# Graph attention layer followed by an edge-filter convolution layer over nodes

A Trainium2 kernel in raw Bass, and a series of changes to it. Each change is traced through the code, then its result is given.

The kernel runs in phases (`prepare_edges`, `prepare_nodes`, `attention_edges`, `finish_attention`, `convolution_edges`, `finish`), each a block of per-engine programs whose buffers and semaphores are released when its `ExitStack` closes. Edges are processed in 270 units of 768, six units to a turn and 45 turns to a pass; the number of passes is read from `h.passes`. In the edge phases the sync engine loads index slots `idx[s]`, Pool gathers node rows into three `xg` slots, the tensor and scalar engines form exponentials, filters and sums, and the vector engine merges each unit into a 32-node window of `acc` (and of `state` for attention, with a running maximum). Node phases walk seven groups of 896 nodes. Within a phase, order between engines, and between most dependent instructions on one engine, comes from semaphores, which the loops compare with a running unit or group count.

## The inputs

The reference program's inputs, by name, type and shape:

~~~text
x: float32 [6250, 128]
src: int32 [206250]
dst: int32 [206250]
edge_attr_50: float32 [206250, 50]
edge_type_3: int32 [206250]
node_type_3: int32 [6250]
L0_gnn_emb_table: float32 [3, 128]
L0_gnn_W: float32 [3, 128, 128]
L0_gnn_att_src: float32 [3, 128]
L0_gnn_att_dst: float32 [3, 128]
L0_gnn_bias: float32 [3, 128]
L1_gnn_fW1: float32 [50, 128]
L1_gnn_fb1: float32 [128]
L1_gnn_fW2: float32 [128, 128]
L1_gnn_fb2: float32 [128]
L1_gnn_dW: float32 [128, 128]
L1_gnn_db: float32 [128]
L1_gnn_uW1: float32 [128, 128]
L1_gnn_ub1: float32 [128]
L1_gnn_uW2: float32 [128, 128]
L1_gnn_ub2: float32 [128]
~~~

## The kernel

This version passes the check below. Parts that the changes do not touch are left out, as marked.

~~~python
import numpy as np
import concourse.bass as bass
from concourse import mybir
from contextlib import ExitStack
N, D, NT, RBF = 6250, 128, 3, 50
E = 206250
P = 128
CH = 6
UE = CH * P
SL = 6
NU = -(-E // (UE * SL)) * SL
TURNS = NU // SL
EP = NU * UE
W = 32
KEYS = NT * W
G = 7
TILES = -(-N // P)
GROUPS = TILES // G
GN = G * P
NP = TILES * P
NW = NP + W
PASSES = NP // W
ROW = 132
TQ = NU // 3
SLOPE = 0.2
EPS = 1e-5
BIG = 1e30
# ... lines 28 to 30 left out
ALU, ACT, AX = mybir.AluOpType, mybir.ActivationFunctionType, mybir.AxisListType
def gather(eng, out, table, idx, done):
    eng.indirect_dma_start(out=out, out_offset=None, in_=table[:, :],
                           in_offset=bass.IndirectOffsetOnAxis(ap=idx, axis=0)).then_inc(done, 16)
class Held:
    def __init__(self, nc, ctx):
        sb = lambda name, shape, dt=fp32: ctx.enter_context(nc.sbuf_tensor(name, shape, dt))
# ... lines 38 to 68 left out
def prepare_edges(nc, h, a):
    with ExitStack() as ctx:
        dst_i = ctx.enter_context(nc.sbuf_tensor("dst_i", [P, NU, CH], i32))
        typ_i = ctx.enter_context(nc.sbuf_tensor("typ_i", [P, NU, CH], i32))
        lim = ctx.enter_context(nc.sbuf_tensor("lim", [P, 2, NU], fp32))
        col = ctx.enter_context(nc.sbuf_tensor("col", [P, 2, 3], fp32))
        span = ctx.enter_context(nc.sbuf_tensor("span", [P, NU], fp32))
        top = ctx.enter_context(nc.sbuf_tensor("top", [P, 1], fp32))
        ps_t = [ctx.enter_context(nc.psum_tensor(f"ps_t{k}", [P, 512], fp32)) for k in range(2)]
        ps_b = [ctx.enter_context(nc.psum_tensor(f"ps_b{k}", [P, 512], fp32)) for k in range(2)]
        sem = lambda name: ctx.enter_context(nc.semaphore("pe_" + name))
        cst_in, dst_in, typ_in = sem("cst_in"), sem("dst_in"), sem("typ_in")
        lims, turned, cols, spread, steps = sem("lims"), sem("turned"), sem("cols"), sem("spread"), sem("steps")
        block = ctx.enter_context(nc.Block())
        @block.sync
        def _(sp):
            sp.dma_start(h.cst[:, :], a["cst"][:, :]).then_inc(cst_in, 16)
            sp.dma_start(dst_i[:, :, :], a["dst"][:, :, :]).then_inc(dst_in, 16)
            sp.dma_start(typ_i[:, :, :], a["edge_type_3"][:, :, :]).then_inc(typ_in, 16)
        @block.vector
        def _(dve):
            nc.vector.memset(h.sweep[:, :], 0.0)
            dve.wait_ge(dst_in, 16)
            nc.vector.tensor_reduce(out=lim[:, 0, :], in_=dst_i[:, :, :], op=ALU.min, axis=AX.X)
            nc.vector.tensor_reduce(out=lim[:, 1, :], in_=dst_i[:, :, :], op=ALU.max, axis=AX.X).then_inc(lims, 1)
            nc.vector.tensor_copy(h.dst[:, :, :], dst_i[:, :, :])
            dve.wait_ge(typ_in, 16)
            nc.vector.tensor_copy(h.typ[:, :, :], typ_i[:, :, :])
            dve.wait_ge(turned, 1)
            for k, op in enumerate((ALU.min, ALU.max)):
                nc.vector.tensor_reduce(out=col[0:TQ, k, :], in_=ps_t[k][0:TQ, 0:3 * P].rearrange("u (q p) -> u q p", q=3),
                                        op=op, axis=AX.X).then_inc(cols, 1)
            dve.wait_ge(spread, 1)
            nc.vector.tensor_copy(h.ubase[:, :], ps_b[0][:, 0:NU]).then_inc(steps, 1)
            dve.wait_ge(steps, 1)
            nc.vector.tensor_tensor(span[:, :], ps_b[1][:, 0:NU], h.ubase[:, :], ALU.subtract).then_inc(steps, 1)
            dve.wait_ge(steps, 2)
            nc.vector.tensor_reduce(out=top[:, :], in_=span[:, :], op=ALU.max, axis=AX.X).then_inc(steps, 1)
            dve.wait_ge(steps, 3)
            nc.vector.tensor_scalar(h.wide[:, :], top[:, :], W - 0.5, None, ALU.is_gt).then_inc(steps, 1)
            dve.wait_ge(steps, 4)
            nc.vector.tensor_scalar(h.narrow[:, :], h.wide[:, :], -1.0, 1.0, ALU.mult, ALU.add)
            nc.vector.tensor_scalar(h.passes[:, :], h.wide[:, :], PASSES - 1.0, 1.0, ALU.mult, ALU.add)
        @block.tensor
        def _(pe):
            pe.wait_ge(cst_in, 16)
            pe.wait_ge(lims, 1)
            for k in range(2):
                for q in range(3):
                    last = nc.tensor.transpose(ps_t[k][0:TQ, q * P:(q + 1) * P], lim[:, k, q * TQ:(q + 1) * TQ], h.ident)
            last.then_inc(turned, 1)
            pe.wait_ge(cols, 2)
            for k in range(2):
                for q in range(3):
                    last = nc.tensor.matmul(ps_b[k][:, q * TQ:(q + 1) * TQ],
                                            col[0:TQ, k, q:q + 1].to_broadcast([TQ, P]), h.ident[0:TQ, 0:TQ],
                                            start=True, stop=True)
            last.then_inc(spread, 1)
def prepare_nodes(nc, h, a, acc, state, table):
    with ExitStack() as ctx:
        sb = lambda name, shape, dt=fp32: ctx.enter_context(nc.sbuf_tensor("pn_" + name, shape, dt))
        pb = lambda name: ctx.enter_context(nc.psum_tensor("pn_" + name, [P, 1024], fp32))
        sem = lambda name: ctx.enter_context(nc.semaphore("pn_" + name))
# ... lines 132 to 143 left out
        ps_s = ctx.enter_context(nc.psum_tensor("ps_s", [P, 512], fp32))
# ... lines 145 to 153 left out
        def _(sp):
            sp.sem_inc(rows_free, 1)
            sp.dma_start(wt[:, :, :], a["w_t"][:, :, :]).then_inc(w_in, 16)
            sp.dma_start(att[:, :], a["att"][:, :]).then_inc(att_in, 16)
            sp.dma_start(emb[:, :], a["L0_gnn_emb_table"][:, :]).then_inc(emb_in, 16)
            sp.dma_start(x[:, :, :], a["x"][0, :, :, :]).then_inc(x_in, 16)
            sp.dma_start(nt_i[:, :], a["node_type_3"][0:1, 0:GN].to_broadcast([3, GN])).then_inc(nt_in, 16)
            with sp.Fori(0, GROUPS - 1) as g:
                sp.wait_ge(x_used, g + 1)
                sp.dma_start(x[:, :, :], a["x"][bass.ds(g + 1, 1), :, :, :].rearrange("o p t f -> (o p) t f")).then_inc(x_in, 16)
                sp.wait_ge(onehot, g + 1)
                sp.dma_start(nt_i[:, :], a["node_type_3"][0:1, bass.ds((g + 1) * GN, GN)].to_broadcast([3, GN])).then_inc(nt_in, 16)
                sp.wait_ge(feat, g + 1)
                sp.wait_ge(as_ok, g + 1)
                sp.dma_start(table[bass.ds(g * GN, GN), :].rearrange("(t p) r -> p t r", p=P), rows[:, :, :]).then_inc(out_done, 16)
                sp.wait_ge(out_done, 16 * g + 16)
                sp.sem_inc(rows_free, 1)
            sp.wait_ge(feat, GROUPS)
            sp.wait_ge(as_ok, GROUPS)
            sp.dma_start(table[(GROUPS - 1) * GN:GROUPS * GN, :].rearrange("(t p) r -> p t r", p=P), rows[:, :, :]).then_inc(out_done, 16)
            sp.wait_ge(out_done, 16 * GROUPS)
        @block.gpsimd
        def _(pool):
            pool.sem_inc(acc_ok, 1)
            pool.iota(kind_i[:, :], pattern=[[0, 1]], base=0, channel_multiplier=1).then_inc(prep, 1)
            pool.wait_ge(prep, 1)
            pool.tensor_copy(kind[:, :], kind_i[:, :]).then_inc(prep, 1)
            for k, (part, value) in enumerate(((state[64:P, :, :], 1.0), (state[0:64, :, NP:NW], 0.0), (acc[:, :, NP:NW], 0.0))):
                pool.wait_ge(prep, k + 2)
                pool.memset(part, value).then_inc(prep, 1)
            pool.wait_ge(prep, 5)
            with pool.Fori(0, GROUPS) as g:
                pool.wait_ge(xt_ok, g + 1)
                for t in range(NT):
                    last = pool.tensor_copy(acc[:, t, bass.ds(g * GN, GN)], xt[:, :])
                last.then_inc(acc_ok, 1)
        @block.tensor
        def _(pe):
            pe.wait_ge(w_in, 16)
            pe.wait_ge(att_in, 16)
            for t in range(NT):
                for k in range(2):
                    c = k * NT + t
                    last = nc.tensor.matmul(ps_s[:, c:c + 1], wt[:, t, :], att[:, c:c + 1], start=True, stop=True)
            last.then_inc(sc_ps, 1)
            pe.wait_ge(emb_in, 16)
            pe.wait_ge(sc_ok, 2)
            with pe.Fori(0, GROUPS) as g:
                pe.wait_ge(onehot, g + 1)
                for t in range(G):
                    last = nc.tensor.matmul(ps_e[:, t * P:(t + 1) * P], nt1h[:, t * P:(t + 1) * P], emb[:, :], start=True, stop=True)
                last.then_inc(emb_ok, 1)
                pe.wait_ge(feat, g + 1)
                for t in range(G):
                    last = nc.tensor.transpose(ps_x[:, t * P:(t + 1) * P], rows[:, t, 0:D], h.ident)
                last.then_inc(xt_ps, 1)
                pe.wait_ge(xt_ok, g + 1)
                for t in range(G):
                    last = nc.tensor.matmul(ps_s[:, 8 + NT * t:8 + NT * t + NT], xt[:, t * P:(t + 1) * P], score[:, 0:NT], start=True, stop=True)
                last.then_inc(as_ps, 1)
                for t in range(NT):
                    pe.wait_ge(row_out, g * NT + t + 1)
                    for k in range(2):
                        last = nc.tensor.matmul(ps_r[0:96, k * 512:k * 512 + GN // 2], rows_w[:, t, :],
                                                xt[:, k * GN // 2:(k + 1) * GN // 2], start=True, stop=True)
                    last.then_inc(row_ps, 1)
        @block.scalar
        def _(act):
            act.wait_ge(epsilon, 1)
            act.sem_inc(row_out, 1)
            with act.Fori(0, GROUPS) as g:
                act.wait_ge(n_var, g + 1)
                nc.scalar.activation(dev[:, :], var[:, :], ACT.Sqrt, bias=eps[:, :], scale=1.0 / D).then_inc(n_dev, 1)
                for t in range(NT):
                    act.wait_ge(row_ps, g * NT + t + 1)
                    nc.scalar.copy(state[0:64, t, bass.ds(g * GN, GN)].rearrange("p (k n) -> p k n", k=2),
                                   ps_r[0:64, :].rearrange("p (k n) -> p k n", k=2)[:, :, 0:GN // 2]).then_inc(row_out, 1)
        @block.vector
        def _(dve):
# ... lines 233 to 242 left out
            with dve.Fori(0, GROUPS) as g:
# ... lines 244 to 251 left out
                dve.wait_ge(x_used, g + 1)
                nc.vector.tensor_tensor(sq[:, :, :], xc[:, :, :], xc[:, :, :], ALU.mult).then_inc(n_sq, 1)
                dve.wait_ge(n_sq, g + 1)
                nc.vector.tensor_reduce(out=var[:, :], in_=sq[:, :, :], op=ALU.add, axis=AX.X).then_inc(n_var, 1)
                dve.wait_ge(n_dev, g + 1)
                nc.vector.reciprocal(inv[:, :], dev[:, :]).then_inc(n_inv, 1)
                dve.wait_ge(n_inv, g + 1)
                nc.vector.tensor_tensor(xc[:, :, :], xc[:, :, :], inv[:, :].unsqueeze(2).to_broadcast([P, G, D]), ALU.mult).then_inc(n_nrm, 1)
                dve.wait_ge(n_nrm, g + 1)
                dve.wait_ge(emb_ok, g + 1)
# ... lines 262 to 271 left out
                nc.vector.scalar_tensor_tensor(out=state[32:64, :, bass.ds(g * GN, GN)], in0=state[32:64, :, bass.ds(g * GN, GN)],
                                               scalar=SLOPE, in1=state[32:64, :, bass.ds(g * GN, GN)],
                                               op0=ALU.mult, op1=ALU.max).then_inc(m_ok, 1)
STEPS = 8
def start_pass(nc, dve, h, r, steps, key_ready, begun, rel, with_type):
# ... lines 277 to 294 left out
    assert done[0] == STEPS
    nc.vector.tensor_scalar(h.key[:, :, :], rel, -1.0, None, ALU.add).then_inc(key_ready, 1)
    dve.wait_ge(key_ready, r + 1)
    dve.sem_inc(begun, 1)
def pass_count(eng, h):
    return eng.value_load(h.passes[0:1, 0:1], min_val=1, max_val=PASSES)
def bases(nc, engine, h, first, count):
    return nc.values_load_multi_w_load_instructions(h.base_i[0:1, bass.ds(first, count)], engines=[engine],
                                                    min_val=0, max_val=N)[1]
def turns(eng, body):
    body(0, True)
    with eng.Fori(1, TURNS) as i:
        body(i, False)
def load_indices(sp, a, h, idx, idx_in, gathered, landed, also=lambda r, i, s: None):
    for s in range(SL):
        sp.dma_start(idx[s][:, :], a["src"][s, :, :]).then_inc(idx_in[s], 16)
    passes = pass_count(sp, h)
    with sp.Fori(0, passes) as r:
        with sp.Fori(0, TURNS - 1) as i:
            for s in range(SL):
                also(r, i, s)
                sp.wait_ge(gathered[s % XS], GI * (PER * (r * TURNS + i) + s // XS + 1))
                sp.dma_start(idx[s][:, :], a["src"][bass.ds((i + 1) * SL + s, 1), :, :].rearrange("o p c -> (o p) c")).then_inc(idx_in[s], 16)
        for s in range(SL):
            also(r, TURNS - 1, s)
            sp.wait_ge(gathered[s % XS], GI * (PER * (r * TURNS + TURNS - 1) + s // XS + 1))
            sp.dma_start(idx[s][:, :], a["src"][s, :, :]).then_inc(idx_in[s], 16)
    for s in range(SL):
        sp.wait_ge(idx_in[s], 16 * (passes * TURNS + 1))
    sp.sem_inc(landed, 1)
def gather_units(pool, h, table, xg, width, idx, idx_in, gathered, xg_free, pool_turn):
    with pool.Fori(0, pass_count(pool, h)) as r:
        with pool.Fori(0, TURNS) as i:
            for s in range(SL):
                pool.wait_ge(idx_in[s], 16 * (r * TURNS + i + 1))
                pool.wait_ge(xg_free, (r * TURNS + i) * SL + s + 1)
                pool.sem_inc(pool_turn, 1)
                for c in range(CH):
                    gather(pool, xg[:, s % XS, c, 0:width], table, idx[s][:, c:c + 1], gathered[s % XS])
XS = 3
PER = SL // XS
GI = 16 * CH
def attention_edges(nc, h, a, acc, state, table):
    with ExitStack() as ctx:
        sb = lambda name, shape, dt=fp32: ctx.enter_context(nc.sbuf_tensor("ae_" + name, shape, dt))
        pb = lambda name: ctx.enter_context(nc.psum_tensor("ae_" + name, [P, 512], fp32))
        sem = lambda name: ctx.enter_context(nc.semaphore("ae_" + name))
# ... lines 342 to 348 left out
        z, lift, drop, gap = (sb(k, [64, KEYS]) for k in ("z", "lift", "drop", "gap"))
        e = sb("e", [P, 2, 2, CH * KEYS])
        e1, e2 = (e[:, k, :, :].rearrange("p b (c k) -> p b c k", c=CH) for k in range(2))
        wgt = e2
        rescale = sb("rescale", [P, 2, KEYS])
        rel = e[:, :, :, :].rearrange("p a b k -> p (a b k)")[:, 0:NU * CH].rearrange("p (u c) -> p u c", c=CH)
        ps_t, ps_z = pb("ps_t"), pb("ps_z")
        ps_c, ps_a, ps_d = ([pb(f"ps_{k}{b}") for b in range(2)] for k in "cad")
        idx_in = [sem(f"idx_in{s}") for s in range(SL)]
        sem_landed = sem("landed")
        gathered = [sem(f"gathered{s}") for s in range(XS)]
        xg_free, pool_turn, steps, key_ready, begun, gap_zero = (sem(k) for k in ("xg_free", "pool_turn", "steps", "key_ready", "begun", "gap_zero"))
        (s_oh, s_pick, s_score, s_off, s_masked, s_high, s_turned, s_highk, s_z, s_zc, s_lift, s_drop, s_gap, s_max,
         s_c, s_e, s_x, s_wgt, s_sum, s_scaled, s_dscaled, s_acc, s_den) = (sem("s_" + k) for k in (
             "oh pick score off masked high turned highk z zc lift drop gap max c e x wgt sum scaled dscaled acc den").split())
        block = ctx.enter_context(nc.Block())
        def kv(ap):
            return ap.rearrange("p (t n) -> p t n", t=NT)
        @block.sync
        def _(sp):
            load_indices(sp, a, h, idx, idx_in, gathered, sem_landed)
        @block.gpsimd
        def _(pool):
            gather_units(pool, h, table, xg, ROW, idx, idx_in, gathered, xg_free, pool_turn)
        @block.scalar
        def _(act):
            with act.Fori(0, pass_count(act, h)) as r:
                def turn(i, first):
                    for s in range(SL):
                        n, b = (r * TURNS + i) * SL + s + 1, s % 2
                        act.wait_ge(s_c, n)
                        nc.scalar.activation(rescale[:, b, :], ps_c[b][:, 2 * KEYS:3 * KEYS], ACT.Exp)
                        if not (first and s < 2):
                            act.wait_ge(s_sum, n - 2)
                        for c in range(CH):
                            nc.scalar.activation(e1[:, b, c, :], ps_c[b][:, 0:KEYS], ACT.Exp, bias=sc1[:, b, c:c + 1])
                            last = nc.scalar.activation(e2[:, b, c, :], ps_c[b][:, KEYS:2 * KEYS], ACT.Exp, bias=sc2[:, b, c:c + 1])
                        last.then_inc(s_e, 1)
                turns(act, turn)
        @block.tensor
        def _(pe):
            pe.sem_inc(xg_free, XS)
            pe.wait_ge(gap_zero, 1)
            with pe.Fori(0, pass_count(pe, h)) as r:
                def sums(n, s):
                    b = s % 2
                    pe.wait_ge(s_wgt, n)
                    for c in range(CH):
                        last = nc.tensor.matmul(ps_a[b][:, 0:KEYS], xg[:, s % XS, c, 0:D], wgt[:, b, c, :], start=(c == 0), stop=(c == CH - 1))
                    last.then_inc(xg_free, 1)
                    for c in range(CH):
                        last = nc.tensor.matmul(ps_d[b][:, 0:KEYS], h.ones, wgt[:, b, c, :], start=(c == 0), stop=(c == CH - 1))
                    last.then_inc(s_sum, 1)
                def turn(i, first):
                    base = bases(nc, mybir.EngineType.PE, h, i * SL, SL)
                    for s in range(SL):
                        n, b = (r * TURNS + i) * SL + s + 1, s % 2
                        pe.wait_ge(s_high, n)
                        nc.tensor.transpose(ps_t[0:KEYS, 0:P], high[:, :], h.ident).then_inc(s_turned, 1)
                        pe.wait_ge(s_highk, n)
                        nc.tensor.matmul(ps_z[:, 0:KEYS], high_k[:, :].to_broadcast([KEYS, P]), h.ident[0:KEYS, 0:KEYS], start=True, stop=False)
                        nc.tensor.matmul(kv(ps_z[:, 0:KEYS]), h.ones[0:1, :], state[0:1, :, bass.ds(base[s], W)], start=False, stop=True).then_inc(s_z, 1)
                        pe.wait_ge(s_max, n)
                        nc.tensor.matmul(ps_c[b][:, 2 * KEYS:3 * KEYS], h.sel_gap[0:64, :], gap[:, :], start=True, stop=True)
                        nc.tensor.matmul(kv(ps_c[b][:, 0:KEYS]), h.sel_pos[0:64, :], state[0:64, :, bass.ds(base[s], W)], start=True, stop=True)
                        nc.tensor.matmul(kv(ps_c[b][:, KEYS:2 * KEYS]), h.sel_neg[0:64, :], state[0:64, :, bass.ds(base[s], W)], start=True, stop=True).then_inc(s_c, 1)
                        if not (first and s < 1):
                            sums(n - 1, (s - 1) % SL)
                pe.wait_ge(key_ready, r + 1)
                pe.sem_inc(begun, 1)
                turns(pe, turn)
                sums((r + 1) * NU, SL - 1)
        @block.vector
        def _(dve):
            nc.vector.memset(gap[:, :], 0.0).then_inc(gap_zero, 1)
            with dve.Fori(0, pass_count(dve, h)) as r:
                def merge_scale(n, s, base, fresh):
                    b = s % 2
                    win = bass.ds(base, W)
                    dve.wait_ge(s_sum, n)
                    if not fresh:
                        dve.wait_ge(s_acc, n - 1)
                        dve.wait_ge(s_den, n - 1)
                    nc.vector.tensor_tensor(acc[:, :, win], acc[:, :, win], kv(rescale[:, b, :]), ALU.mult).then_inc(s_scaled, 1)
                    nc.vector.tensor_tensor(state[64:65, :, win], state[64:65, :, win], kv(rescale[64:65, b, :]), ALU.mult).then_inc(s_dscaled, 1)
                def merge_add(n, s, base):
                    b = s % 2
                    win = bass.ds(base, W)
                    dve.wait_ge(s_scaled, n)
                    nc.vector.tensor_tensor(acc[:, :, win], acc[:, :, win], kv(ps_a[b][:, 0:KEYS]), ALU.add).then_inc(s_acc, 1)
                    dve.wait_ge(s_dscaled, n)
                    nc.vector.tensor_tensor(state[64:65, :, win], state[64:65, :, win], kv(ps_d[b][64:65, 0:KEYS]), ALU.add).then_inc(s_den, 1)
                def larger(n, s):
                    b = s % 2
# ... lines 443 to 449 left out
                def turn(i, first):
                    back = 0 if first else 2
                    base = bases(nc, mybir.EngineType.DVE, h, i * SL - back, SL + back)
                    for s in range(SL):
# ... lines 454 to 460 left out
                        nc.vector.tensor_tensor(oh3[:, :, :], types.unsqueeze(2).to_broadcast([P, CH, NT]),
                                                h.iota[:, 0:NT].unsqueeze(1).to_broadcast([P, CH, NT]), ALU.is_equal).then_inc(s_oh, 1)
                        nc.vector.tensor_tensor(off[:, b, :, :], h.iota.unsqueeze(1).to_broadcast([P, CH, KEYS]),
                                                keys.unsqueeze(2).to_broadcast([P, CH, KEYS]), ALU.not_equal).then_inc(s_off, 1)
                        dve.wait_ge(s_oh, n)
                        dve.wait_ge(gathered[s % XS], GI * (PER * (r * TURNS + i) + s // XS + 1))
                        nc.vector.tensor_tensor(pick[:, :, :], oh3[:, :, :], xg[:, s % XS, :, D:D + NT], ALU.mult).then_inc(s_pick, 1)
                        if lag2:
                            merge_scale(n - 2, s, before, first and s == 2)
# ... lines 470 to 476 left out
                        nc.vector.scalar_tensor_tensor(out=masked[:, :, :], in0=off[:, b, :, :], scalar=-BIG,
                                                       in1=sc1[:, b, :].unsqueeze(2).to_broadcast([P, CH, KEYS]), op0=ALU.mult, op1=ALU.add).then_inc(s_masked, 1)
                        dve.wait_ge(s_masked, n)
                        nc.vector.tensor_reduce(out=high[:, :], in_=masked[:, :, :].rearrange("p c k -> p k c"), op=ALU.max, axis=AX.X).then_inc(s_high, 1)
                        if lag1:
                            larger(n - 1, s - 1)
                        dve.wait_ge(s_turned, n)
                        nc.vector.tensor_reduce(out=high_k[:, :], in_=ps_t[0:KEYS, 0:P], op=ALU.max, axis=AX.X).then_inc(s_highk, 1)
                        if lag1:
                            weights(n - 1, s - 1)
                        dve.wait_ge(s_z, n)
                        nc.vector.tensor_copy(z[32:33, :], ps_z[32:33, 0:KEYS]).then_inc(s_zc, 1)
                        dve.wait_ge(s_zc, n)
                        nc.vector.scalar_tensor_tensor(out=lift[32:33, :], in0=z[32:33, :], scalar=SLOPE, in1=z[32:33, :], op0=ALU.mult, op1=ALU.max).then_inc(s_lift, 1)
                        dve.wait_ge(s_lift, n)
                        if lag1:
                            dve.wait_ge(s_max, n - 1)
                        m = state[32:33, :, bass.ds(now, W)]
                        nc.vector.tensor_tensor(kv(drop[32:33, :]), m, kv(lift[32:33, :]), ALU.subtract).then_inc(s_drop, 1)
                        dve.wait_ge(s_drop, n)
                        nc.vector.tensor_scalar(gap[32:33, :], drop[32:33, :], 0.0, None, ALU.min)
                        nc.vector.tensor_tensor(m, m, kv(lift[32:33, :]), ALU.max).then_inc(s_max, 1)
                start_pass(nc, dve, h, r, steps, key_ready, begun, rel, True)
                turns(dve, turn)
# ... lines 501 to 507 left out
                merge_add(n, SL - 1, base[1])
                dve.wait_ge(s_acc, n)
                dve.wait_ge(s_den, n)
def finish_attention(nc, h, a, acc, state, table, ypre):
    with ExitStack() as ctx:
        sb = lambda name, shape, dt=fp32: ctx.enter_context(nc.sbuf_tensor("fa_" + name, shape, dt))
        pb = lambda name: ctx.enter_context(nc.psum_tensor("fa_" + name, [P, 1024], fp32))
        sem = lambda name: ctx.enter_context(nc.semaphore("fa_" + name))
        w, bias, dw, db = sb("w", [P, NT, D]), sb("bias", [NT, D]), sb("dw", [P, D]), sb("db", [1, D])
        att = sb("att_sum", [P, NT, GN])
        x, xc = sb("x", [P, G, D]), sb("xc", [P, G, D])
        nrm = sb("nrm", [P, G, D])
        mean, var, dev, inv, eps = sb("mean", [P, G]), sb("var", [P, G]), sb("dev", [P, G]), sb("inv", [P, G]), sb("eps", [P, 1])
        ht = sb("ht", [P, GN])
        hd = sb("hd", [P, G, D])
        ps_n, ps_o, ps_h, ps_m = pb("ps_n"), pb("ps_o"), pb("ps_h"), pb("ps_m")
        (w_in, x_in, y_done, t_done, y_free, t_free, epsilon, s_den, s_rden, s_att, s_out, s_x1, s_sum, s_mean, s_cen,
         s_sq, s_var, s_dev, s_inv, s_nrm, s_relu, s_y, s_turned, s_ht, s_hd, s_hdc) = (sem("f_" + k) for k in (
             "w_in x_in y_done t_done y_free t_free eps den rden att out x1 sum mean cen sq var dev inv nrm relu y turned ht hd hdc").split())
        block = ctx.enter_context(nc.Block())
        @block.sync
        def _(sp):
            sp.sem_inc(y_free, 1)
            sp.dma_start(w[:, :, :], a["L0_gnn_W"].rearrange("t i o -> i t o")).then_inc(w_in, 16)
            sp.dma_start(bias[:, :], a["L0_gnn_bias"][:, :]).then_inc(w_in, 16)
            sp.dma_start(dw[:, :], a["L1_gnn_dW"][:, :]).then_inc(w_in, 16)
            sp.dma_start(db[:, :], a["L1_gnn_db"].rearrange("(o f) -> o f", o=1)).then_inc(w_in, 16)
            with sp.Fori(0, GROUPS) as g:
                sp.wait_ge(y_free, g + 1)
                sp.dma_start(x[:, :, :], a["x"][bass.ds(g, 1), :, :, :].rearrange("o p t f -> (o p) t f")).then_inc(x_in, 16)
                sp.wait_ge(s_y, g + 1)
                sp.dma_start(ypre[bass.ds(g, 1), :, :, :].rearrange("o p t f -> (o p) t f"), x[:, :, :]).then_inc(y_done, 16)
                sp.wait_ge(y_done, 16 * g + 16)
                sp.sem_inc(y_free, 1)
        @block.gpsimd
        def _(pool):
            pool.sem_inc(t_free, 1)
            with pool.Fori(0, GROUPS) as g:
                pool.wait_ge(s_hdc, g + 1)
                pool.dma_start(table[bass.ds(g * GN, GN), :].rearrange("(t p) r -> p t r", p=P), hd[:, :, :]).then_inc(t_done, 16)
                pool.wait_ge(t_done, 16 * g + 16)
                pool.sem_inc(t_free, 1)
        @block.tensor
        def _(pe):
            pe.wait_ge(w_in, 64)
            with pe.Fori(0, GROUPS) as g:
                for t in range(NT):
                    pe.wait_ge(s_rden, NT * g + t + 1)
                    for k in range(2):
                        last = nc.tensor.matmul(ps_n[:, k * 512:k * 512 + GN // 2], h.sel_den, state[:, t, bass.ds(g * GN + k * (GN // 2), GN // 2)],
                                                start=True, stop=True)
                    last.then_inc(s_den, 1)
                pe.wait_ge(s_att, NT * g + NT)
                for j in range(G):
                    for t in range(NT):
                        nc.tensor.matmul(ps_o[:, j * P:(j + 1) * P], att[:, t, j * P:(j + 1) * P], w[:, t, :], start=(t == 0), stop=False)
                    last = nc.tensor.matmul(ps_o[:, j * P:(j + 1) * P], h.ones[0:NT, :], bias[:, :], start=False, stop=True)
                last.then_inc(s_out, 1)
                pe.wait_ge(s_relu, g + 1)
                for j in range(G):
                    last = nc.tensor.transpose(ps_h[:, j * P:(j + 1) * P], nrm[:, j, :], h.ident)
                last.then_inc(s_turned, 1)
                pe.wait_ge(s_ht, g + 1)
                for j in range(G):
                    nc.tensor.matmul(ps_m[:, j * P:(j + 1) * P], ht[:, j * P:(j + 1) * P], dw[:, :], start=True, stop=False)
                    last = nc.tensor.matmul(ps_m[:, j * P:(j + 1) * P], h.ones[0:1, :], db[:, :], start=False, stop=True)
                last.then_inc(s_hd, 1)
        @block.scalar
        def _(act):
            act.wait_ge(epsilon, 1)
            with act.Fori(0, GROUPS) as g:
                act.wait_ge(s_var, g + 1)
                nc.scalar.activation(dev[:, :], var[:, :], ACT.Sqrt, bias=eps[:, :], scale=1.0 / D).then_inc(s_dev, 1)
                act.wait_ge(s_turned, g + 1)
                nc.scalar.copy(ht[:, :], ps_h[:, 0:GN]).then_inc(s_ht, 1)
                act.wait_ge(s_hd, g + 1)
                act.wait_ge(t_free, g + 1)
                nc.scalar.copy(hd[:, :, :].rearrange("p t f -> p (t f)"), ps_m[:, 0:GN]).then_inc(s_hdc, 1)
        @block.vector
        def _(dve):
            dve.sem_inc(s_rden, 1)
            nc.vector.memset(eps[:, :], EPS).then_inc(epsilon, 1)
            with dve.Fori(0, GROUPS) as g:
                for t in range(NT):
                    dve.wait_ge(s_den, NT * g + t + 1)
                    nc.vector.reciprocal(att[:, t, :].rearrange("p (k n) -> p k n", k=2),
                                         ps_n[:, :].rearrange("p (k n) -> p k n", k=2)[:, :, 0:GN // 2]).then_inc(s_rden, 1)
                    dve.wait_ge(s_rden, NT * g + t + 2)
                    nc.vector.tensor_tensor(att[:, t, :], acc[:, t, bass.ds(g * GN, GN)], att[:, t, :], ALU.mult).then_inc(s_att, 1)
                dve.wait_ge(x_in, 16 * g + 16)
                dve.wait_ge(s_out, g + 1)
                xf = x[:, :, :].rearrange("p t f -> p (t f)")
                nc.vector.tensor_tensor(xf, xf, ps_o[:, 0:GN], ALU.add).then_inc(s_x1, 1)
                dve.wait_ge(s_x1, g + 1)
                nc.vector.tensor_reduce(out=mean[:, :], in_=x[:, :, :], op=ALU.add, axis=AX.X).then_inc(s_sum, 1)
                dve.wait_ge(s_sum, g + 1)
                nc.vector.tensor_scalar(mean[:, :], mean[:, :], 1.0 / D, None, ALU.mult).then_inc(s_mean, 1)
                dve.wait_ge(s_mean, g + 1)
                nc.vector.tensor_tensor(xc[:, :, :], x[:, :, :], mean[:, :].unsqueeze(2).to_broadcast([P, G, D]), ALU.subtract).then_inc(s_cen, 1)
                dve.wait_ge(s_cen, g + 1)
                nc.vector.tensor_tensor(nrm[:, :, :], xc[:, :, :], xc[:, :, :], ALU.mult).then_inc(s_sq, 1)
                dve.wait_ge(s_sq, g + 1)
                nc.vector.tensor_reduce(out=var[:, :], in_=nrm[:, :, :], op=ALU.add, axis=AX.X).then_inc(s_var, 1)
                dve.wait_ge(s_dev, g + 1)
                nc.vector.reciprocal(inv[:, :], dev[:, :]).then_inc(s_inv, 1)
                dve.wait_ge(s_inv, g + 1)
                nc.vector.tensor_tensor(xc[:, :, :], xc[:, :, :], inv[:, :].unsqueeze(2).to_broadcast([P, G, D]), ALU.mult).then_inc(s_nrm, 1)
                dve.wait_ge(s_nrm, g + 1)
                nc.vector.tensor_scalar(nrm[:, :, :], xc[:, :, :], 0.0, None, ALU.max).then_inc(s_relu, 1)
                dve.wait_ge(s_relu, g + 1)
                nc.vector.tensor_tensor(x[:, :, :], x[:, :, :], nrm[:, :, :], ALU.add).then_inc(s_y, 1)
def convolution_edges(nc, h, a, acc, table):
    with ExitStack() as ctx:
        sb = lambda name, shape, dt=fp32: ctx.enter_context(nc.sbuf_tensor("ce_" + name, shape, dt))
        pb = lambda name, n=1024: ctx.enter_context(nc.psum_tensor("ce_" + name, [P, n], fp32))
        sem = lambda name: ctx.enter_context(nc.semaphore("ce_" + name))
        H = UE // 2
# ... lines 625 to 627 left out
        ea = sb("ea", [RBF, XS, UE])
        hid = sb("hid", [P, 2, UE])
        flt, msg = sb("flt", [P, CH, D]), sb("msg", [P, 2, CH, D])
        hot = sb("hot", [P, 2, CH, W])
        rel = sb("rel", [P, NU, CH])
        ps_h = pb("ps_h")
        ps_f = [pb(f"ps_f{b}") for b in range(2)]
        ps_a = [pb(f"ps_a{b}", 512) for b in range(2)]
        idx_in = [sem(f"idx_in{s}") for s in range(SL)]
        sem_landed = sem("landed")
        gathered = [sem(f"gathered{s}") for s in range(XS)]
        ea_in = [sem(f"ea_in{s}") for s in range(XS)]
        (w_in, xg_free, pool_turn, ea_free, steps, key_ready, begun, cleared, s_hid, s_act, s_flt, s_bias, s_hot, s_msg, s_sum, s_acc) = (
            sem("c_" + k) for k in "w_in xg_free pool_turn ea_free steps key_ready begun cleared hid act flt bias hot msg sum acc".split())
        block = ctx.enter_context(nc.Block())
        @block.sync
        def _(sp):
            sp.dma_start(fw1[:, :], a["L1_gnn_fW1"][:, :]).then_inc(w_in, 16)
            sp.dma_start(fb1[:, :], a["L1_gnn_fb1"].rearrange("(f o) -> f o", o=1)).then_inc(w_in, 16)
            sp.dma_start(fw2[:, :], a["L1_gnn_fW2"][:, :]).then_inc(w_in, 16)
            sp.dma_start(fb2[:, :], a["L1_gnn_fb2"].rearrange("(o f) -> o f", o=1).to_broadcast([P, D])).then_inc(w_in, 16)
            def attributes(r, i, s):
                n = (r * TURNS + i) * SL + s + 1
                sp.wait_ge(s_hid, n)
                sp.dma_start(ea[:, s % XS, :], a["edge_attr_50"][:, bass.ds((i * SL + s) * UE, UE)]).then_inc(ea_in[s % XS], 16)
            load_indices(sp, a, h, idx, idx_in, gathered, sem_landed, attributes)
        @block.scalar
        def _(act):
            act.wait_ge(w_in, 64)
            with act.Fori(0, pass_count(act, h)) as r:
                def turn(i, first):
                    for s in range(SL):
                        n, b = (r * TURNS + i) * SL + s + 1, s % 2
                        act.wait_ge(s_hid, n + XS)
                        if not (first and s < 2):
                            act.wait_ge(s_flt, n - 2)
                        nc.scalar.activation(hid[:, b, :].rearrange("p (k e) -> p k e", k=2), ps_h[:, :].rearrange("p (k e) -> p k e", k=2)[:, :, 0:H],
                                             ACT.Silu, bias=fb1[:, :]).then_inc(s_act, 1)
                turns(act, turn)
        @block.gpsimd
        def _(pool):
            gather_units(pool, h, table, xg, D, idx, idx_in, gathered, s_msg, pool_turn)
        @block.tensor
        def _(pe):
            pe.sem_inc(s_hid, XS)
            pe.wait_ge(w_in, 64)
            with pe.Fori(0, pass_count(pe, h)) as r:
# ... lines 675 to 686 left out
                def turn(i, first):
                    for s in range(SL):
                        n = (r * TURNS + i) * SL + s + 1
                        if not (first and s < 1):
                            pe.wait_ge(s_act, n - 1)
                        pe.wait_ge(ea_in[s % XS], 16 * (PER * (r * TURNS + i) + s // XS + 1))
                        for k in range(2):
                            last = nc.tensor.matmul(ps_h[:, k * 512:k * 512 + H], fw1[:, :], ea[:, s % XS, k * H:(k + 1) * H], start=True, stop=True)
                        last.then_inc(s_hid, 1)
                        if not (first and s < 2):
                            sums(n - 2, s)
                        if not (first and s < 1):
                            filters(n - 1, s - 1)
# ... lines 700 to 705 left out
        def _(dve):
            dve.sem_inc(s_msg, XS)
            nc.vector.memset(h.sweep[:, :], 0.0).then_inc(cleared, 1)
            nc.vector.memset(acc[:, :], 0.0).then_inc(cleared, 1)
            dve.wait_ge(cleared, 2)
# ... lines 711 to 752 left out
def finish(nc, h, a, acc, ypre, out):
    with ExitStack() as ctx:
        sb = lambda name, shape, dt=fp32: ctx.enter_context(nc.sbuf_tensor("fi_" + name, shape, dt))
        pb = lambda name: ctx.enter_context(nc.psum_tensor("fi_" + name, [P, 1024], fp32))
        sem = lambda name: ctx.enter_context(nc.semaphore("fi_" + name))
# ... lines 758 to 763 left out
        def _(sp):
            sp.sem_inc(y_free, 1)
            sp.dma_start(w1[:, :], a["L1_gnn_uW1"][:, :]).then_inc(w_in, 16)
            sp.dma_start(b1[:, :], a["L1_gnn_ub1"].rearrange("(f o) -> f o", o=1)).then_inc(w_in, 16)
            sp.dma_start(w2[:, :], a["L1_gnn_uW2"][:, :]).then_inc(w_in, 16)
            sp.dma_start(b2[:, :], a["L1_gnn_ub2"].rearrange("(o f) -> o f", o=1)).then_inc(w_in, 16)
            with sp.Fori(0, GROUPS) as g:
                sp.wait_ge(y_free, g + 1)
                sp.dma_start(y[:, :, :], ypre[bass.ds(g, 1), :, :, :].rearrange("o p t f -> (o p) t f")).then_inc(y_in, 16)
                sp.wait_ge(s_y, g + 1)
                sp.dma_start(out[bass.ds(g * GN, GN), :].rearrange("(t p) f -> p t f", p=P), y[:, :, :]).then_inc(out_done, 16)
                sp.wait_ge(out_done, 16 * g + 16)
                sp.sem_inc(y_free, 1)
        @block.tensor
        def _(pe):
            pe.wait_ge(w_in, 64)
            with pe.Fori(0, GROUPS) as g:
                for k in range(2):
                    last = nc.tensor.matmul(ps_u[:, k * 512:k * 512 + GN // 2], w1[:, :], acc[:, bass.ds(g * GN + k * (GN // 2), GN // 2)], start=True, stop=True)
                last.then_inc(s_u, 1)
                pe.wait_ge(s_hid, g + 1)
                for j in range(G):
                    nc.tensor.matmul(ps_y[:, j * P:(j + 1) * P], hid[:, j * P:(j + 1) * P], w2[:, :], start=True, stop=False)
                    last = nc.tensor.matmul(ps_y[:, j * P:(j + 1) * P], h.ones[0:1, :], b2[:, :], start=False, stop=True)
                last.then_inc(s_v, 1)
                pe.wait_ge(s_y, g + 1)
        @block.scalar
        def _(act):
            act.wait_ge(w_in, 64)
            with act.Fori(0, GROUPS) as g:
                act.wait_ge(s_u, g + 1)
                nc.scalar.activation(hid[:, :].rearrange("p (k n) -> p k n", k=2), ps_u[:, :].rearrange("p (k n) -> p k n", k=2)[:, :, 0:GN // 2],
                                     ACT.Silu, bias=b1[:, :]).then_inc(s_hid, 1)
        @block.vector
        def _(dve):
            with dve.Fori(0, GROUPS) as g:
                dve.wait_ge(y_in, 16 * g + 16)
                dve.wait_ge(s_v, g + 1)
                yf = y[:, :, :].rearrange("p t f -> p (t f)")
                nc.vector.tensor_tensor(yf, yf, ps_y[:, 0:GN], ALU.add).then_inc(s_y, 1)
def program(nc, a, out):
    table0 = nc.dram_tensor("table0", (NP, ROW), fp32).ap()
    table1 = nc.dram_tensor("table1", (NP, D), fp32).ap()
    ypre = nc.dram_tensor("ypre", (GROUPS, P, G, D), fp32).ap()
    with ExitStack() as ctx:
        h = Held(nc, ctx)
        prepare_edges(nc, h, a)
        with ExitStack() as att:
            acc = att.enter_context(nc.sbuf_tensor("att_acc", [P, NT, NW], fp32))
            state = att.enter_context(nc.sbuf_tensor("state", [P, NT, NW], fp32))
# ... lines 814 to 816 left out
        acc = ctx.enter_context(nc.sbuf_tensor("conv_acc", [P, NW], fp32))
        convolution_edges(nc, h, a, acc, table1)
        finish(nc, h, a, acc, ypre, out)
def kernel(**inputs):
# ... lines 821 to 841 left out
    a = {k[3:]: nc.dram_tensor(k, v.shape, mybir.dt.from_np(v.dtype), kind="ExternalInput").ap() for k, v in arrays.items()}
    out = nc.dram_tensor("out_x", (NP, D), fp32, kind="ExternalOutput").ap()
# ... lines 844 to 847 left out
~~~

## The check

Each version is built for the chip and then run in the instruction-level simulator with its race detector on. The run must end, and the outputs must be finite and agree with the reference within bounds. A version can fail by a data race (a PSUM bank conflict among them), a semaphore race, a deadlock, NaN or inf, wrong values, a read of memory that it has not written, or a refusal by the build. The simulator fills memory that was never written with NaN and refuses most reads of bytes that still belong to an earlier tile.

## Change 1, to the kernel above

~~~diff
--- before.py
+++ after.py
@@ -305,11 +305,10 @@
     body(0, True)
     with eng.Fori(1, TURNS) as i:
         body(i, False)
-def load_indices(sp, a, h, idx, idx_in, gathered, landed, also=lambda r, i, s: None):
+def load_indices(sp, a, h, idx, idx_in, gathered, also=lambda r, i, s: None):
     for s in range(SL):
         sp.dma_start(idx[s][:, :], a["src"][s, :, :]).then_inc(idx_in[s], 16)
-    passes = pass_count(sp, h)
-    with sp.Fori(0, passes) as r:
+    with sp.Fori(0, pass_count(sp, h)) as r:
         with sp.Fori(0, TURNS - 1) as i:
             for s in range(SL):
                 also(r, i, s)
@@ -319,9 +318,6 @@
             also(r, TURNS - 1, s)
             sp.wait_ge(gathered[s % XS], GI * (PER * (r * TURNS + TURNS - 1) + s // XS + 1))
             sp.dma_start(idx[s][:, :], a["src"][s, :, :]).then_inc(idx_in[s], 16)
-    for s in range(SL):
-        sp.wait_ge(idx_in[s], 16 * (passes * TURNS + 1))
-    sp.sem_inc(landed, 1)
 def gather_units(pool, h, table, xg, width, idx, idx_in, gathered, xg_free, pool_turn):
     with pool.Fori(0, pass_count(pool, h)) as r:
         with pool.Fori(0, TURNS) as i:
@@ -355,7 +351,6 @@
         ps_t, ps_z = pb("ps_t"), pb("ps_z")
         ps_c, ps_a, ps_d = ([pb(f"ps_{k}{b}") for b in range(2)] for k in "cad")
         idx_in = [sem(f"idx_in{s}") for s in range(SL)]
-        sem_landed = sem("landed")
         gathered = [sem(f"gathered{s}") for s in range(XS)]
         xg_free, pool_turn, steps, key_ready, begun, gap_zero = (sem(k) for k in ("xg_free", "pool_turn", "steps", "key_ready", "begun", "gap_zero"))
         (s_oh, s_pick, s_score, s_off, s_masked, s_high, s_turned, s_highk, s_z, s_zc, s_lift, s_drop, s_gap, s_max,
@@ -366,7 +361,7 @@
             return ap.rearrange("p (t n) -> p t n", t=NT)
         @block.sync
         def _(sp):
-            load_indices(sp, a, h, idx, idx_in, gathered, sem_landed)
+            load_indices(sp, a, h, idx, idx_in, gathered)
         @block.gpsimd
         def _(pool):
             gather_units(pool, h, table, xg, ROW, idx, idx_in, gathered, xg_free, pool_turn)
@@ -514,7 +509,7 @@
         pb = lambda name: ctx.enter_context(nc.psum_tensor("fa_" + name, [P, 1024], fp32))
         sem = lambda name: ctx.enter_context(nc.semaphore("fa_" + name))
         w, bias, dw, db = sb("w", [P, NT, D]), sb("bias", [NT, D]), sb("dw", [P, D]), sb("db", [1, D])
-        att = sb("att_sum", [P, NT, GN])
+        rden, att = sb("rden", [P, GN]), sb("att_sum", [P, NT, GN])
         x, xc = sb("x", [P, G, D]), sb("xc", [P, G, D])
         nrm = sb("nrm", [P, G, D])
         mean, var, dev, inv, eps = sb("mean", [P, G]), sb("var", [P, G]), sb("dev", [P, G]), sb("inv", [P, G]), sb("eps", [P, 1])
@@ -590,10 +585,10 @@
             with dve.Fori(0, GROUPS) as g:
                 for t in range(NT):
                     dve.wait_ge(s_den, NT * g + t + 1)
-                    nc.vector.reciprocal(att[:, t, :].rearrange("p (k n) -> p k n", k=2),
+                    nc.vector.reciprocal(rden[:, :].rearrange("p (k n) -> p k n", k=2),
                                          ps_n[:, :].rearrange("p (k n) -> p k n", k=2)[:, :, 0:GN // 2]).then_inc(s_rden, 1)
                     dve.wait_ge(s_rden, NT * g + t + 2)
-                    nc.vector.tensor_tensor(att[:, t, :], acc[:, t, bass.ds(g * GN, GN)], att[:, t, :], ALU.mult).then_inc(s_att, 1)
+                    nc.vector.tensor_tensor(att[:, t, :], acc[:, t, bass.ds(g * GN, GN)], rden[:, :], ALU.mult).then_inc(s_att, 1)
                 dve.wait_ge(x_in, 16 * g + 16)
                 dve.wait_ge(s_out, g + 1)
                 xf = x[:, :, :].rearrange("p t f -> p (t f)")
@@ -634,7 +629,6 @@
         ps_f = [pb(f"ps_f{b}") for b in range(2)]
         ps_a = [pb(f"ps_a{b}", 512) for b in range(2)]
         idx_in = [sem(f"idx_in{s}") for s in range(SL)]
-        sem_landed = sem("landed")
         gathered = [sem(f"gathered{s}") for s in range(XS)]
         ea_in = [sem(f"ea_in{s}") for s in range(XS)]
         (w_in, xg_free, pool_turn, ea_free, steps, key_ready, begun, cleared, s_hid, s_act, s_flt, s_bias, s_hot, s_msg, s_sum, s_acc) = (
@@ -650,7 +644,7 @@
                 n = (r * TURNS + i) * SL + s + 1
                 sp.wait_ge(s_hid, n)
                 sp.dma_start(ea[:, s % XS, :], a["edge_attr_50"][:, bass.ds((i * SL + s) * UE, UE)]).then_inc(ea_in[s % XS], 16)
-            load_indices(sp, a, h, idx, idx_in, gathered, sem_landed, attributes)
+            load_indices(sp, a, h, idx, idx_in, gathered, attributes)
         @block.scalar
         def _(act):
             act.wait_ge(w_in, 64)
~~~

The change drops the closing waits on `idx_in` and the `landed` increment from `load_indices`, and gives `finish_attention` a separate `rden` buffer for the reciprocals. Two things are to be checked: whether the next `t`'s `reciprocal` writes `rden` only after the multiply has read it, and whether the last loads into `idx[s]` have landed before a later phase reuses their memory and semaphores.

`reciprocal` t writes `rden`, and the multiply reads it and increments `s_att`. The next `reciprocal` waits for `s_den` at `NT * g + t + 2`, which the tensor engine raises once `s_rden` has that value, that is after `reciprocal` t alone. `s_att` is first waited on after all three t, by `pe.wait_ge(s_att, NT * g + NT)`. The multiply is therefore unordered against the next write, which is a fault. The first `s_den` needs `pe.wait_ge(w_in, 64)`, though, so the load of `w` comes earlier.

With R passes each `idx_in[s]` counts one opening load and 45R reloads, 16(45R + 1) in all. Pool's largest target, `16 * (r * TURNS + i + 1)`, is 16 · 45R, so the final reload is waited on by nobody. `attention_edges` gives its memory back, and `finish_attention` allocates `w` first and loads it first on the same sync queue. The Trainium skill's page "DMA: Bandwidth & Descriptors" says that two DMAs on one queue are unordered without a completion wait. A late reload of `idx[s]` and a load into the same bytes, such as that of `w`, are a data race.

Verdict: it fails with a data race.

Result: the version failed with a data race.

~~~text
RaceCondition: Single-core race (core 0)
WRITE(fa_w) without proper synchronization with prior op WRITE(ae_idx0) that updates ae_idx_in0 to 736, but this WRITE only waited on ae_idx_in0 >= 720. Both are SDMA packets (numbered per (queue, engine) ring, over the whole run, in the order their producers registered them): prior is packets on HWDGE queue of SP (qSPDynamicHW) engines 0,1,2,3,4,5,6,7,8,9,10,11,12,13,14,15 (#297 on engine 0); current is packets on HWDGE queue of SP (qSPDynamicHW) engines 0,1,2,3,4,5,6,7,8,9,10,11,12,13,14,15 (#303 on engine 0): same ring (engine 0), but no packet from #297 up to (not including) #303 carries D [cut]
[cut]
~~~

## Change 2, to the kernel above

~~~diff
--- before.py
+++ after.py
@@ -514,7 +514,7 @@
         pb = lambda name: ctx.enter_context(nc.psum_tensor("fa_" + name, [P, 1024], fp32))
         sem = lambda name: ctx.enter_context(nc.semaphore("fa_" + name))
         w, bias, dw, db = sb("w", [P, NT, D]), sb("bias", [NT, D]), sb("dw", [P, D]), sb("db", [1, D])
-        att = sb("att_sum", [P, NT, GN])
+        rden, att = sb("rden", [P, GN]), sb("att_sum", [P, NT, GN])
         x, xc = sb("x", [P, G, D]), sb("xc", [P, G, D])
         nrm = sb("nrm", [P, G, D])
         mean, var, dev, inv, eps = sb("mean", [P, G]), sb("var", [P, G]), sb("dev", [P, G]), sb("inv", [P, G]), sb("eps", [P, 1])
@@ -590,10 +590,10 @@
             with dve.Fori(0, GROUPS) as g:
                 for t in range(NT):
                     dve.wait_ge(s_den, NT * g + t + 1)
-                    nc.vector.reciprocal(att[:, t, :].rearrange("p (k n) -> p k n", k=2),
+                    nc.vector.reciprocal(rden[:, :].rearrange("p (k n) -> p k n", k=2),
                                          ps_n[:, :].rearrange("p (k n) -> p k n", k=2)[:, :, 0:GN // 2]).then_inc(s_rden, 1)
                     dve.wait_ge(s_rden, NT * g + t + 2)
-                    nc.vector.tensor_tensor(att[:, t, :], acc[:, t, bass.ds(g * GN, GN)], att[:, t, :], ALU.mult).then_inc(s_att, 1)
+                    nc.vector.tensor_tensor(att[:, t, :], acc[:, t, bass.ds(g * GN, GN)], rden[:, :], ALU.mult).then_inc(s_att, 1)
                 dve.wait_ge(x_in, 16 * g + 16)
                 dve.wait_ge(s_out, g + 1)
                 xf = x[:, :, :].rearrange("p t f -> p (t f)")
~~~

The change makes `finish_attention` write the reciprocals to a new buffer, `rden`, instead of in place in `att[:, t, :]`. Two things are to be checked: whether the `reciprocal` of the next `t` overwrites `rden` only after the `tensor_tensor` of this `t` has read it, and whether `rden` fits in SBUF beside `acc`, `state` and the other buffers of that phase.

In group 0, `dve.sem_inc(s_rden, 1)` lets the tensor engine fill `ps_n` and raise `s_den` to 1. `reciprocal` 0 then writes all 896 columns of `rden` and raises `s_rden` to 2. That value releases two things at once: the multiply of t = 0, which reads `rden`, and `pe.wait_ge(s_rden, NT * g + t + 1)` for t = 1, whose matmuls raise `s_den` to 2.

`reciprocal` 1 waits only for that 2. The multiply reports on `s_att`, and its waiter, `pe.wait_ge(s_att, NT * g + NT)`, stands after all three t. Queue order fixes when the two vector instructions issue; no wait proves that the multiply has finished reading before `rden` is rewritten. The write of `rden` for t = 1 races with the read for t = 0.

On size, `rden` is 3,584 bytes per partition. The phase's buffers then take 35,444 beside 151,296 for `acc` and `state`, 186,740 of about 208 KiB usable, before `h`. Space is not what breaks; the shared buffer is.

Verdict: it fails with a data race.

Result: the version failed with a data race.

~~~text
RaceCondition: Single-core race (core 0)
WRITE(fa_rden) without proper synchronization with prior op READ(fa_rden) which is DVE instruction #5247, but this WRITE is only synchronized with DVE instructions through #5246.
Prior Instruction I-2644 : DVE TensorTensor out=[dt.float32@fa_att_sum_set:[[2688, 128], [1, 896]]] in=[dt.float32@att_acc_set:R[DVE_tmp_2649][[18912, 128], [1, 896]], dt.float32@fa_rden_set:[[896, 128], [1, 896]]] op=AluOpType.mult  update:S[fa_f_att]++1
Current Instruction I-2652 : DVE Reciprocal wait:S[fa_f_den]>=R[DVE_tmp_2641] out=[dt.float32@fa_rden_set:[[896, 128], [1, 896]]] in=[dt.float32@fa_ps_n_set:[[1024, 128], [512, 2], [1, 448]]]  update:S[fa_f_rden]++1
~~~

## Change 3, to the kernel above

~~~diff
--- before.py
+++ after.py
@@ -397,7 +397,7 @@
                         last = nc.tensor.matmul(ps_a[b][:, 0:KEYS], xg[:, s % XS, c, 0:D], wgt[:, b, c, :], start=(c == 0), stop=(c == CH - 1))
                     last.then_inc(xg_free, 1)
                     for c in range(CH):
-                        last = nc.tensor.matmul(ps_d[b][:, 0:KEYS], h.ones, wgt[:, b, c, :], start=(c == 0), stop=(c == CH - 1))
+                        last = nc.tensor.matmul(ps_d[b][64:65, 0:KEYS], h.ones[:, 0:1], wgt[:, b, c, :], start=(c == 0), stop=(c == CH - 1))
                     last.then_inc(s_sum, 1)
                 def turn(i, first):
                     base = bases(nc, mybir.EngineType.PE, h, i * SL, SL)
@@ -406,8 +406,8 @@
                         pe.wait_ge(s_high, n)
                         nc.tensor.transpose(ps_t[0:KEYS, 0:P], high[:, :], h.ident).then_inc(s_turned, 1)
                         pe.wait_ge(s_highk, n)
-                        nc.tensor.matmul(ps_z[:, 0:KEYS], high_k[:, :].to_broadcast([KEYS, P]), h.ident[0:KEYS, 0:KEYS], start=True, stop=False)
-                        nc.tensor.matmul(kv(ps_z[:, 0:KEYS]), h.ones[0:1, :], state[0:1, :, bass.ds(base[s], W)], start=False, stop=True).then_inc(s_z, 1)
+                        nc.tensor.matmul(ps_z[0:65, 0:KEYS], high_k[:, :].to_broadcast([KEYS, 65]), h.ident[0:KEYS, 0:KEYS], start=True, stop=False)
+                        nc.tensor.matmul(kv(ps_z[0:65, 0:KEYS]), h.ones[0:1, 0:65], state[0:1, :, bass.ds(base[s], W)], start=False, stop=True).then_inc(s_z, 1)
                         pe.wait_ge(s_max, n)
                         nc.tensor.matmul(ps_c[b][:, 2 * KEYS:3 * KEYS], h.sel_gap[0:64, :], gap[:, :], start=True, stop=True)
                         nc.tensor.matmul(kv(ps_c[b][:, 0:KEYS]), h.sel_pos[0:64, :], state[0:64, :, bass.ds(base[s], W)], start=True, stop=True)
~~~

The change narrows the matmul outputs in `attention_edges`, `ps_d[b]` to partition 64 and `ps_z` to partitions 0 to 64, with stationary operands cut to match. Two things are to be checked: whether every reader of `ps_d` and `ps_z` stays within the partitions still written, and whether a one-column `h.ones[:, 0:1]` matmul may write at partition 64 and accumulates there over `CH`.

`merge_add` reads `ps_d[b][64:65, 0:KEYS]` into row 64 of `state`, the one partition that is still written. `ps_z` is copied by `nc.vector.tensor_copy(z[32:33, :], ps_z[32:33, 0:KEYS])`, and `lift`, `drop` and `m` follow on partition 32, inside 0 to 64. Both `ps_z` matmuls shrink alike: stationary [96, 65] against the 96-row identity, then [1, 65] against `state[0:1]`. The second therefore adds onto the same 65 partitions. These readers stay within the written range.

A one-column stationary of 128 rows yields one output row. It is placed at partition 64, a legal column-tile start (0, 32, 64 or 96). `ps_d[b]` is 512 fp32, a whole bank. On the Trainium skill's page "PSUM — Partial Sum Buffer", the first matmul's clear covers that bank on the written quadrant, 64 to 95. `start=(c == 0)` clears there once, and the five later matmuls write the same quadrant and 96 columns, so they add. Row 64 gets the sum of `wgt` over all 768 edges, as a ones column gives.

Verdict: it passes the check.

Result: the version passed the check.
